# A change to a kernel

A Trainium2 kernel in raw Bass. Each change is traced through the code before it is run; then its result is given, and at the end why.

## The inputs

From the reference program:

~~~python
kernel_name = 'mk_hybrid_d1_jaxref_r8_2a3c00'
~~~

The reference program's inputs, by name, type and shape:

~~~text
L0_attn_a_x: float32 [8, 512, 128]
L0_attn_a_w_qkv: float32 [384, 128]
L0_attn_a_w_proj: float32 [128, 128]
L0_attn_a_b_proj: float32 [128]
L0_attn_b_W_in: float32 [772, 128]
L0_attn_b_conv_w: float32 [512, 4]
L0_attn_b_conv_b: float32 [512]
L0_attn_b_dt_bias: float32 [4]
L0_attn_b_A_log: float32 [4]
L0_attn_b_D: float32 [4]
L0_attn_b_norm_w: float32 [256]
L0_attn_b_W_out: float32 [128, 256]
L0_ffn_scale: float32 [128]
L0_ffn_gate_w: float32 [16, 128]
L0_ffn_gate_b: float32 [16]
L0_ffn_mlp1_w: float32 [16, 256, 128]
L0_ffn_mlp1_b: float32 [16, 256]
L0_ffn_mlp2_w: float32 [16, 128, 128]
L0_ffn_mlp2_b: float32 [16, 128]
~~~

## The kernel

This version passes the check below. Parts that the changes do not touch are left out, as marked.

~~~python
from contextlib import ExitStack
import numpy as np
import concourse.bass as bass
from concourse import mybir
F32 = mybir.dt.float32
F32R = mybir.dt.float32r
BF16 = mybir.dt.bfloat16
ALU = mybir.AluOpType
ACT = mybir.ActivationFunctionType
AX = mybir.AxisListType
P = 128
NB = 8
SEQ = 512
NT = SEQ // P
D = 128
NE = 16
TOPK = 4
I = 128
HEAD = 8
LN_EPS = 1e-5
ALPHA = 1.702
LIMIT = 7.0
CONV_W = 4
NH = 4
HD = 64
DI = NH * HD
NJ = 4
PARTS = 3
PSTEP = 32
LOWEST = -3.0e38
PE_TILES = (0, 1)
DVE_TILES = (2, 3)
def build(nc, x, w_qkv, w_proj, b_proj, W_in, conv_w, conv_b, dt_bias, A_log, Dskip, norm_w, W_out,
          ffn_scale, gate_w, gate_b, mlp1_w, mlp1_b, mlp2_w, mlp2_b, out):
    with ExitStack() as ctx:
        def sb(name, shape, dt=F32):
            return ctx.enter_context(nc.sbuf_tensor(name, shape, dt))
        def sem(name):
            return ctx.enter_context(nc.semaphore(name))
        X = sb("X", [P, NB, NT, D])
        ffn_hi = sb("ffn_hi", [P, NB, SEQ], F32R)
        ffn_lo = sb("ffn_lo", [P, NB, SEQ], F32R)
        route = sb("route", [PARTS * PSTEP, NB, SEQ], BF16)
        ident = sb("ident", [P, P])
# ... lines 45 to 47 left out
        after = sb("after", [P, P])
# ... lines 49 to 54 left out
        vec_row = sb("vec_row", [1, 160])
        scale_col = sb("scale_col", [P, 1])
        w1_rows = sb("w1_rows", [P, NE, D])
        w2_rows = sb("w2_rows", [P, NE, I])
        b1_rows = sb("b1_rows", [NE, 2 * I])
        b2_rows = sb("b2_rows", [PARTS * PSTEP, D])
        a_qk = sb("a_qk", [P, D])
        vpg = sb("vpg", [P, 2 * D + NE])
        wvT, wpT, gateT = vpg[:, 0:D], vpg[:, D:2 * D], vpg[:, 2 * D:]
        vecs = sb("vecs", [P, 160])
        w1_hi = sb("w1_hi", [P, NE, I], F32R)
        w1_lo = sb("w1_lo", [P, NE, I], F32R)
        w2_hi = sb("w2_hi", [P, NE, D], F32R)
        w2_lo = sb("w2_lo", [P, NE, D], F32R)
        b1T = sb("b1T", [P, NE])
        b2_parts = sb("b2_parts", [PARTS * PSTEP, PARTS, D], BF16)
        ln1_st = sb("ln1_st", [P, NT, 6])
        ln1_mv = sb("ln1_mv", [P, NT, 2])
# ... lines 73 to 79 stand in the diff
        t0 = sb("t0", [P, NT, D])
        tT = sb("tT", [P, SEQ])
# ... lines 82 to 87 left out
        in_rows = sb("in_rows", [P, 6, D])
        dt_rows = sb("dt_rows", [NH, D])
        out_rows = sb("out_rows", [P, DI])
        conv_taps = sb("conv_taps", [P, NJ, CONV_W])
        col_rows = sb("col_rows", [NJ + 2, P])
        cols = sb("cols", [P, NJ + 2])
        conv_bias, norm_col = cols[:, 0:NJ], cols[:, NJ:]
        tapT = sb("tapT", [P, len(PE_TILES), CONV_W, P])
        bcT = sb("bcT", [P, len(DVE_TILES), P])
        zT = sb("zT", [P, DI])
        dtT = sb("dtT", [P, NH])
        outT = sb("outT", [P, 2, D])
        skip_diag = sb("skip_diag", [P, 2, P])
        neg_A = sb("neg_A", [P, NH])
        with ExitStack() as stage:
            def own(name, shape, dt=F32):
# ... lines 104 to 111 stand in the diff
            neg_max = own("neg_max", [P, NT])
            row_sum = own("row_sum", [P, NT])
            row_rec = own("row_rec", [P, NT])
        with ExitStack() as stage:
            NR = 4
            act_ring = own("act_ring", [P, 2, SEQ])
            s_ring = own("s_ring", [P, 2, SEQ])
            s_hi = own("s_hi", [P, NR, SEQ], F32R)
            s_lo = own("s_lo", [P, NR, SEQ], F32R)
# ... lines 121 to 126 stand in the diff
            dt_tmp = own("dt_tmp", [P, 7, NT * NH])
# ... lines 128 to 131 left out
            tap_rows = segs
# ... lines 133 to 147 left out
            gT = own("gT", [P, 2, SEQ])
        ps = ctx.enter_context(nc.psum_tensor("ps", [P, 8, 512], F32))
        def bank(i):
            return ps[:, i, :]
# ... lines 152 to 157 stand in the diff
        prep_sb = sem("prep_sb")
        prep2_ps = sem("prep2_ps")
        prep2_sb = sem("prep2_sb")
        prep2_hi = sem("prep2_hi")
        b2_split = sem("b2_split")
        stored = sem("stored")
# ... lines 164 to 168 left out
        VB, VG, VDT, VA, VD = 0, D, D + NE, D + NE + NH, D + NE + 2 * NH
# ... lines 170 to 172 left out
        S1 = {n: sem("attn_" + n) for n in (
            "stats", "aggr", "rstd", "xn", "xnT_ps", "xnT", "q_ps", "q", "v_ps", "v", "scores", "max", "probs",
            "pT_ps", "pT", "o_ps", "rec", "o", "y_ps", "xb", "x1")}
# ... lines 176 to 179 left out
        R1 = router_sems("router1_")
# ... lines 181 to 185 left out
        M = {n: sem("ssm_" + n) for n in (
            "stats", "aggr", "rstd", "xn", "uT_ps", "uT", "cv_ps", "tap", "conv", "raw", "xs", "z_ps", "z_raw", "zs", "dt_ps", "dt_x",
            "dt_m", "dt_u", "log", "dt", "a", "dk_ps", "decay", "ramp", "cb_ps", "cb", "xb_ps", "xb", "seg_ps", "segs",
            "gram", "end", "xw", "st_ps", "state_d", "state", "y_ps", "y_off", "y", "g", "sq", "rms", "gn", "gT_ps",
            "gT", "o_ps", "x")}
        w_ssm = sem("w_ssm")
        taps_ready = sem("taps_ready")
        prep3_ps = sem("prep3_ps")
        prep3_sb = sem("prep3_sb")
        block = ctx.enter_context(nc.Block())
        PREP3 = 9
        PH = len(PE_TILES)
        def wait(eng, s, value):
# ... lines 199 to 219 stand in the diff
        @block.sync
        def _(eng):
            eng.dma_start(X[:, 0, :, :], x[0].rearrange("(p r) d -> p r d", r=NT)).then_inc(x_first, 16)
# ... lines 223 to 231 stand in the diff
            eng.dma_start(b1_rows[:, :], mlp1_b).then_inc(w_ffn, 16)
            eng.dma_start(in_rows[:, :, :], W_in[0:6 * P].rearrange("(m p) d -> p m d", p=P)).then_inc(w_ssm, 16)
            eng.dma_start(dt_rows[:, :], W_in[6 * P:]).then_inc(w_ssm, 16)
            eng.dma_start(out_rows[:, :], W_out).then_inc(w_ssm, 16)
            eng.dma_start(conv_taps[:, :, :], conv_w.rearrange("(j p) w -> p j w", p=P)).then_inc(w_ssm, 16)
            eng.dma_start(col_rows[0:NJ, :], conv_b.rearrange("(j p) -> j p", p=P)).then_inc(w_ssm, 16)
# ... lines 238 to 246 left out
        def _(eng):
# ... lines 248 to 295 left out
            def router_stash(R, b):
                eng.wait_ge(R["t"], b + 1).then_inc(gate_pool, 1)
                eng.wait_ge(R["t_hi"], b + 1).then_inc(gate_pool, 1)
                eng.tensor_tensor(ffn_lo[:, b, :], tT[:, :], ffn_hi[:, b, :].bitcast(F32),
                                  ALU.subtract).then_inc(R["stash"], 1)
            def ln1_chain(b):
                wait(eng, S1["aggr"], NT * b + NT)
                wait(eng, S1["xn"], NT * b)
                eng.tensor_tensor(ln1_ve[:, :], ln1_mv[:, :, 1], eps4[:, :], ALU.add).then_inc(S1["rstd"], 1)
                wait(eng, S1["rstd"], 2 * b + 1)
# ... lines 306 to 324 stand in the diff
                eng.tensor_tensor(ln1_ve[:, :], ln1_mv[:, :, 1], eps4[:, :], ALU.add).then_inc(M["rstd"], 1)
                wait(eng, M["rstd"], 2 * b + 1)
                eng.tensor_tensor(ln1_rs[:, :], ln1_ve[:, :], mhalf4[:, :], ALU.pow).then_inc(M["rstd"], 1)
            def ramps(b, par, c):
# ... lines 329 to 364 left out
            def step(i, odd, first, second, third, fourth):
# ... lines 366 to 385 left out
                if first:
                    ramps(i + 1, 1 - odd, 0)
                    ramps(i + 1, 1 - odd, 1)
                if second:
                    gate(i, odd, 3)
                    rms(i, 3)
# ... lines 392 to 427 stand in the diff
                wait(eng, R["stash"], b)
                eng.activation(tT[:, :], bank(at), ACT.Copy, scale=scale_col[:, 0:1]).then_inc(R["t"], 1)
                eng.wait_ge(R["t"], b + 1).then_inc(gate_act, 1)
                eng.activation(ffn_hi[:, b, :], tT[:, :], ACT.Copy).then_inc(R["t_hi"], 1)
            def router_exp(R, b):
                wait(eng, R["shift"], b + 1)
                wait(eng, R["em"], b)
                eng.activation(rt_tmp[:, 1, :, :], rt_tmp[:, 0, :, :], ACT.Exp).then_inc(R["exp"], 1)
            def router_out(R, b, rt_bank):
# ... lines 437 to 466 stand in the diff
            def split(F, b, e):
                wait(eng, F["s"], NE * b + e + 1)
                wait(eng, F["out"], NE * b + e + 1 - NR)
                wait(eng, F["lo"], NE * b + e + 1 - NR)
# ... lines 471 to 476 stand in the diff
                        eng.activation(act_ring[:, e % 2, :], bank(e % 4), ACT.Silu, bias=b1T[:, e:e + 1],
                                       scale=ALPHA).then_inc(F["act"], 1)
                        if e:
# ... lines 480 to 518 stand in the diff
                wait(eng, M["cv_ps"], NJ * b + k + 1)
                wait(eng, M["xs"], b)
                eng.activation(conv_acc[:, j, :], bank(6 + k), ACT.Identity, bias=conv_bias[:, j:j + 1],
                               scale=conv_taps[:, j, CONV_W - 1:CONV_W]).then_inc(M["tap"], 1)
# ... lines 523 to 638 left out
            with eng.Fori(2, NB) as b:
                ffn(F2, b, False)
            ffn(F2, NB, False, True)
# ... lines 642 to 647 stand in the diff
                for r in range(NT):
                    eng.bn_aggr(ln1_mv[:, r, :], ln1_st[:, r, :]).then_inc(S1["aggr"], 1)
            def xn_out(b):
                wait(eng, S1["rstd"], 2 * b + 2)
                wait(eng, S1["xnT_ps"], b)
# ... lines 653 to 662 stand in the diff
                    wait(eng, S1["probs"], NT * (b - 1) + r + 1)
# ... lines 664 to 680 stand in the diff
                for r in range(NT):
                    eng.bn_stats(rt_st[:, r, :], X[:, b, r, :]).then_inc(R["stats"], 1)
# ... lines 683 to 685 left out
            def router_norm(R, b):
                wait(eng, R["pool"], 9 * b + 9)
                wait(eng, R["t_ps"], b)
                for r in range(NT):
                    eng.tensor_scalar(t0[:, r, :], X[:, b, r, :], rt_mv[:, r, 0:1], rt_small[:, 6, r:r + 1],
                                      ALU.subtract, ALU.mult).then_inc(R["t0"], 1)
                eng.wait_ge(R["t0"], NT * b + NT).then_inc(gate_dve, 1)
                for r in range(NT):
# ... lines 694 to 699 stand in the diff
            def router_top(R, b):
                sh, ex, mk, em, rt, rest = (rt_tmp[:, k, :, :] for k in range(6))
                eng.wait_ge(R["lg"], b + 1).then_inc(gate_dve, 1)
                for r in range(NT):
                    eng.max(top8[:, r, :], logits[:, r, 0:NE]).then_inc(R["max"], 1)
                wait(eng, R["max"], NT * b + NT)
                eng.memset(top8[:, :, TOPK:], LOWEST).then_inc(R["cut"], 1)
                wait(eng, R["exp"], b)
                eng.tensor_tensor(sh, logits[:, :, 0:NE], top8[:, :, 0:1].to_broadcast([P, NT, NE]),
                                  ALU.subtract).then_inc(R["shift"], 1)
                eng.wait_ge(R["cut"], b + 1).then_inc(gate_dve, 1)
                for r in range(NT):
                    eng.match_replace(replaced[:, r, :], top8[:, r, :], logits[:, r, :], LOWEST).then_inc(R["rep"], 1)
                wait(eng, R["rep"], NT * b + NT)
                eng.tensor_tensor(mk, replaced[:, :, 0:NE], logits[:, :, 0:NE], ALU.not_equal).then_inc(R["mask"], 1)
            def router_weights(R, b):
# ... lines 716 to 727 left out
                link(eng.tensor_tensor(rt, em, rt_sum[:, 1, :].unsqueeze(2).to_broadcast([P, NT, NE]), ALU.mult))
# ... lines 729 to 731 left out
# ... lines 732 to 785 stand in the diff
                eng.tensor_tensor(s_lo[:, e % NR, :], s_ring[:, e % 2, :], s_hi[:, e % NR, :].bitcast(F32),
                                  ALU.subtract).then_inc(F["lo"], 1)
            def ffn(F, b, peeled, tail=False):
                for e in range(NE):
                    if e == 9 and (tail or not peeled):
                        wait(eng, F["back"], b)
# ... lines 792 to 804 left out
            eng.wait_ge(prep2_sb, 10)
            ffn(F1, 0, True)
            ffn(F1, 1, False)
# ... lines 808 to 823 stand in the diff
            def ssm_stats(b):
                for r in range(NT):
                    eng.bn_stats(ln1_st[:, r, :], X[:, b, r, :]).then_inc(M["stats"], 1)
# ... lines 827 to 976 left out
            with eng.Fori(2, NB) as b:
                ffn(F2, b, False)
            ffn(F2, NB, False, True)
# ... lines 980 to 1011 stand in the diff
                    wait(eng, S1["probs"], NT * b + r + 1)
# ... lines 1013 to 1032 stand in the diff
                bank_free()
                for r in range(NT):
                    mm = eng.transpose(bank(at)[:, r * P:(r + 1) * P], t0[:, r, :], ident[:, :])
                mm.then_inc(R["t_ps"], 1)
            def router_logits(R, b, lg_bank, bank_free):
                wait(eng, R["t"], b + 1)
                bank_free()
                for r in range(NT):
                    mm = eng.matmul(lg_bank[:, r * NE:(r + 1) * NE], tT[:, r * P:(r + 1) * P], gateT, start=True, stop=True)
                mm.then_inc(R["lg_ps"], 1)
            def router_parts(R, b, rt_bank, bank_free):
                wait(eng, R["lo"], b + 1)
                bank_free()
                for r in range(NT):
# ... lines 1047 to 1083 stand in the diff
                wait(eng, F["lo"], NE * b + e + 1)
                if e == 0:
                    wait(eng, F["acc_sb"], b)
# ... lines 1087 to 1113 left out
            eng.wait_ge(prep2_sb, 10)
            eng.wait_ge(b2_split, 4)
            eng.wait_ge(R1["stash"], NB)
            ffn(F1, 0, True)
            ffn(F1, 1, False)
# ... lines 1119 to 1141 stand in the diff
                wait(eng, M["z_raw"], 2 * b)
                for r in range(NT):
                    mm = eng.transpose(bank(7)[:, r * P:(r + 1) * P], xn[:, r, :], ident[:, :])
                mm.then_inc(M["uT_ps"], 1)
            def project_in(b, k):
# ... lines 1147 to 1169 stand in the diff
                wait(eng, M["a"], b + 1)
                wait(eng, M["state"], (NT - 1) * b)
                a_all = dt_a[:, par, 1, :, :].rearrange("p c h -> p (c h)")
# ... lines 1173 to 1175 left out
            def front(b, par, c):
                n = NT * b + c
                at = slice(c * P, (c + 1) * P)
# ... lines 1179 to 1306 left out
~~~

## The check

Each version is built for the chip and then run in the instruction-level simulator with its race detector on. The run must end, and the outputs must be finite and agree with the reference within bounds. A version can fail by a data race, a semaphore race, a deadlock, NaN or inf, wrong values, a read of memory that it has not written, or a refusal by the build. The simulator fills memory that was never written with NaN and refuses most reads of bytes that still belong to an earlier tile.

## Change 1, to the kernel above

~~~diff
--- before.py
+++ after.py
@@ -73,7 +73,6 @@
         ln1_ve = sb("ln1_ve", [P, NT])
         ln1_rs = sb("ln1_rs", [P, NT])
         xn = sb("xn", [P, NT, D])
-        xnT = sb("xnT", [P, SEQ])
         rt_st = sb("rt_st", [P, NT, 6])
         rt_mv = sb("rt_mv", [P, NT, 2])
         rt_small = sb("rt_small", [P, 9, NT])
@@ -104,8 +103,9 @@
                 return stage.enter_context(nc.sbuf_tensor(name, shape, dt))
             proj_rows = own("proj_rows", [P, D])
             qkv_rows = own("qkv_rows", [P, 3, D])
-            qT = own("qT", [P, SEQ])
-            v = own("v", [P, NT, D])
+            xnT = own("xnT", [P, 2, SEQ])
+            qT = own("qT", [P, 2, SEQ])
+            v = own("v", [P, 2, NT, D])
             probs = own("probs", [P, NT, SEQ])
             probsT = own("probsT", [P, NT, NT, P])
             attn = own("attn", [P, NT, D])
@@ -121,6 +121,7 @@
             acc_sb = own("acc_sb", [P, SEQ])
             b2_rest = own("b2_rest", [PARTS * PSTEP, 2, D])
         with ExitStack() as stage:
+            uT = own("uT", [P, SEQ])
             conv_acc = own("conv_acc", [P, NJ, SEQ])
             xs = own("xs", [P, 2, NJ, SEQ])
             zs = own("zs", [P, 2, NT, DI])
@@ -152,6 +153,7 @@
         x_first = sem("x_first")
         x_rest = sem("x_rest")
         w_attn = sem("w_attn")
+        w_vecs = sem("w_vecs")
         w_ffn = sem("w_ffn")
         consts = sem("consts")
         prep_ps = sem("prep_ps")
@@ -199,21 +201,15 @@
             if isinstance(value, int) and value <= 0:
                 return
             eng.wait_ge(s, value)
-        def skew(eng, step, count=NB):
-            step(-1, True, False, False)
-            step(0, True, True, False)
-            step(1, True, True, True)
-            with eng.Fori(2, count - 1) as i:
-                step(i, True, True, True)
-            step(count - 1, False, True, True)
-            step(count, False, False, True)
-        def skew_pairs(eng, step, count=NB):
+        def skew_pairs(eng, step, count=NB, tail=()):
             for i in range(-1, 3):
                 step(i, i % 2, True, i >= 0, i >= 1, i >= 2)
             with eng.Fori(3, count - 2, 2) as i:
                 step(i, 1, True, True, True, True)
                 step(i + 1, 0, True, True, True, True)
             for i in range(count - 1, count + 2):
+                if tail and i >= count:
+                    tail[i - count]()
                 step(i, i % 2, False, i < count, i <= count, True)
         def least(a, cap):
             return min(a, cap) if isinstance(a, int) else a
@@ -223,9 +219,6 @@
             eng.dma_start(qkv_rows[:, :, :], w_qkv.rearrange("(m p) d -> p m d", p=P)).then_inc(w_attn, 16)
             eng.dma_start(proj_rows[:, :], w_proj).then_inc(w_attn, 16)
             eng.dma_start(gate_rows[:, :], gate_w).then_inc(w_attn, 16)
-            for at, src in ((VB, b_proj), (VG, gate_b), (VDT, dt_bias), (VA, A_log), (VD, Dskip)):
-                eng.dma_start(vec_row[0:1, at:at + src.shape[0]], src.rearrange("(a n) -> a n", a=1)).then_inc(w_attn, 16)
-            eng.dma_start(scale_col[:, :], ffn_scale.rearrange("(p a) -> p a", a=1)).then_inc(w_attn, 16)
             eng.dma_start(X[:, 1:NB, :, :], x[1:NB].rearrange("b (p r) d -> p b r d", r=NT)).then_inc(x_rest, 16)
             eng.dma_start(w1_rows[:, :, :], mlp1_w.rearrange("e (i two) d -> i two e d", two=2)[:, 0]).then_inc(w_ffn, 16)
             eng.dma_start(w2_rows[:, :, :], mlp2_w.rearrange("e h i -> h e i")).then_inc(w_ffn, 16)
@@ -306,19 +299,21 @@
                 eng.tensor_tensor(ln1_rs[:, :], ln1_ve[:, :], mhalf4[:, :], ALU.pow).then_inc(S1["rstd"], 1)
             def add_bias(b):
                 eng.wait_ge(S1["xn"], NT * b + NT).then_inc(gate_pool, 1)
+                if isinstance(b, int) and b == 0:
+                    eng.wait_ge(prep_sb, 3)
                 eng.tensor_tensor(X[:, b, :, :], X[:, b, :, :],
                                   b_proj_all.unsqueeze(1).to_broadcast([P, NT, D]), ALU.add).then_inc(S1["xb"], 1)
             eng.wait_ge(consts, N_CONST)
-            eng.wait_ge(prep_sb, 3)
-            def step(i, first, second, third):
+            def step(i, odd, first, second, third, fourth):
+                if first:
+                    ln1_chain(i + 1)
+                if fourth:
+                    router_stash(R1, i - 2)
                 if third:
                     router_chain(R1, i - 1)
                 if first:
-                    ln1_chain(i + 1)
                     add_bias(i + 1)
-                if third:
-                    router_stash(R1, i - 1)
-            skew(eng, step)
+            skew_pairs(eng, step)
             def ssm_norm(b):
                 wait(eng, M["aggr"], NT * b + NT)
                 wait(eng, M["xn"], NT * b)
@@ -392,36 +387,50 @@
             skew_pairs(eng, step)
         @block.scalar
         def _(eng):
+            for at, src in ((VB, b_proj), (VG, gate_b), (VDT, dt_bias), (VA, A_log), (VD, Dskip)):
+                eng.dma_start(vec_row[0:1, at:at + src.shape[0]], src.rearrange("(a n) -> a n", a=1)).then_inc(w_vecs, 16)
+            eng.dma_start(scale_col[:, :], ffn_scale.rearrange("(p a) -> p a", a=1)).then_inc(w_vecs, 16)
             eng.wait_ge(prep_ps, 1)
             eng.activation(a_qk[:, :], bank(0)[:, 0:D], ACT.Copy, scale=float(HEAD) ** -0.5).then_inc(prep_sb, 1)
             eng.wait_ge(prep_ps, 2)
             eng.activation(vpg[:, :], bank(1)[:, 0:2 * D + NE], ACT.Copy).then_inc(prep_sb, 1)
             eng.wait_ge(prep_ps, 3)
             eng.activation(vecs[:, 0:VEND], bank(2)[:, 0:VEND], ACT.Copy).then_inc(prep_sb, 1)
-            def exps(b):
-                for r in range(NT):
+            def exps(b, rs):
+                for r in rs:
                     wait(eng, S1["max"], NT * b + r + 1)
                     if r == 0:
                         wait(eng, S1["rec"], b)
                     wait(eng, S1["pT_ps"], NT * (b - 1) + r + 1)
                     eng.activation(probs[:, r, :], bank(r), ACT.Exp, bias=neg_max[:, r:r + 1],
                                    accum_out=row_sum[:, r:r + 1]).then_inc(S1["probs"], 1)
-            def pT(b):
-                for r in range(NT):
+            def pT(b, rs):
+                for r in rs:
                     wait(eng, S1["pT_ps"], NT * b + r + 1)
                     wait(eng, S1["o_ps"], b)
                     eng.activation(probsT[:, r, :, :], bank(r).rearrange("k (t q) -> k t q", t=NT),
                                    ACT.Copy).then_inc(S1["pT"], 1)
-            def xnT_out(b):
+            def xnT_out(b, par):
                 wait(eng, S1["xnT_ps"], b + 1)
-                wait(eng, S1["v_ps"], b)
-                wait(eng, S1["scores"], NT * b)
-                eng.activation(xnT[:, :].rearrange("d (p r) -> d r p", r=NT),
+                wait(eng, S1["v_ps"], b - 1)
+                wait(eng, S1["scores"], NT * (b - 1))
+                eng.activation(xnT[:, par, :].rearrange("d (p r) -> d r p", r=NT),
                                bank(4).rearrange("d (r p) -> d r p", r=NT), ACT.Copy).then_inc(S1["xnT"], 1)
-            def v_out(b):
+            def q_out(b, par):
+                wait(eng, S1["q_ps"], b + 1)
+                wait(eng, S1["scores"], NT * (b - 1))
+                eng.activation(qT[:, par, :], bank(4), ACT.Copy).then_inc(S1["q"], 1)
+            def v_out(b, par):
                 wait(eng, S1["v_ps"], b + 1)
-                wait(eng, S1["o_ps"], b)
-                eng.activation(v[:, :, :], bank(6).rearrange("k (t h) -> k t h", t=NT), ACT.Copy).then_inc(S1["v"], 1)
+                wait(eng, S1["o_ps"], b - 1)
+                eng.activation(v[:, par, :, :], bank(6).rearrange("k (t h) -> k t h", t=NT), ACT.Copy).then_inc(S1["v"], 1)
+            def attn_out(b):
+                wait(eng, S1["rec"], b + 1)
+                wait(eng, S1["o_ps"], b + 1)
+                wait(eng, S1["y_ps"], b)
+                for r in range(NT):
+                    eng.activation(attn[:, r, :], bank(5)[:, r * D:(r + 1) * D], ACT.Copy,
+                                   scale=row_rec[:, r:r + 1]).then_inc(S1["o"], 1)
             def router_t(R, b, at):
                 wait(eng, R["t_ps"], b + 1)
                 wait(eng, R["lg_ps"], b)
@@ -437,30 +446,52 @@
                 eng.wait_ge(R["rt_ps"], b + 1).then_inc(gate_act, 1)
                 eng.activation(route[:, b, :], rt_bank.bitcast(BF16)[0:PARTS * PSTEP, 0:SEQ],
                                ACT.Copy).then_inc(R["route"], 1)
-            def step(i, first, second, third):
-                if second:
-                    exps(i)
-                if third:
-                    router_t(R1, i - 1, 6)
-                if second:
-                    pT(i)
-                if first:
-                    xnT_out(i + 1)
-                if third:
-                    router_exp(R1, i - 1)
-                if first:
-                    v_out(i + 1)
-                if third:
-                    router_out(R1, i - 1, bank(4))
-            skew(eng, step)
-            for quad in range(NE // 4):
-                eng.wait_ge(prep2_ps, quad + 1)
-                eng.activation(w1_hi[:, 4 * quad:4 * quad + 4, :], bank(quad).rearrange("d (e i) -> d e i", e=4),
-                               ACT.Copy).then_inc(prep2_hi, 1)
-            for quad in range(NE // 4):
-                eng.wait_ge(prep2_ps, 4 + quad + 1)
-                eng.activation(w2_hi[:, 4 * quad:4 * quad + 4, :], bank(quad).rearrange("i (e h) -> i e h", e=4),
-                               ACT.Copy, scale=(LIMIT + 1.0) / ALPHA).then_inc(prep2_hi, 1)
+            def step(i, odd, first, second, third, fourth):
+                if second:
+                    exps(i, (0, 1))
+                if fourth:
+                    router_t(R1, i - 2, 7)
+                if second:
+                    exps(i, (2, 3))
+                    pT(i, range(NT))
+                if first:
+                    xnT_out(i + 1, 1 - odd)
+                if fourth:
+                    router_exp(R1, i - 2)
+                if first:
+                    q_out(i + 1, 1 - odd)
+                    v_out(i + 1, 1 - odd)
+                if second:
+                    attn_out(i)
+                if fourth:
+                    router_out(R1, i - 2, bank(7))
+            def expert_weights_1():
+                for quad in range(NE // 4):
+                    eng.wait_ge(prep2_ps, quad + 1)
+                    eng.activation(w1_hi[:, 4 * quad:4 * quad + 4, :], bank(quad).rearrange("d (e i) -> d e i", e=4),
+                                   ACT.Copy).then_inc(prep2_hi, 1)
+            def expert_weights_2():
+                for quad in range(NE // 4):
+                    eng.wait_ge(prep2_ps, 4 + quad + 1)
+                    eng.activation(w2_hi[:, 4 * quad:4 * quad + 4, :], bank(quad).rearrange("i (e h) -> i e h", e=4),
+                                   ACT.Copy, scale=(LIMIT + 1.0) / ALPHA).then_inc(prep2_hi, 1)
+                for k in range(PH):
+                    eng.wait_ge(prep3_ps, k + 1)
+                    eng.activation(tapT[:, k, :, :], bank(k).rearrange("d (w c) -> d w c", w=CONV_W),
+                                   ACT.Copy).then_inc(prep3_sb, 1)
+                eng.wait_ge(prep3_ps, PH + 1)
+                eng.activation(bcT[:, :, :], bank(2)[:, 0:2 * P].rearrange("d (j c) -> d j c", j=2),
+                               ACT.Copy).then_inc(prep3_sb, 1)
+                eng.activation(zT[:, :], bank(2)[:, 2 * P:4 * P], ACT.Copy).then_inc(prep3_sb, 1)
+                eng.wait_ge(prep3_ps, PH + 2)
+                eng.activation(dtT[:, :], bank(3)[:, 0:NH], ACT.Copy).then_inc(prep3_sb, 1)
+                eng.activation(cols[:, :], bank(3)[:, NH:NH + NJ + 2], ACT.Copy).then_inc(prep3_sb, 1)
+                eng.wait_ge(prep3_sb, PH + 4)
+                for j in range(2):
+                    eng.activation(outT[:, j, :], bank(3)[:, P * (j + 1):P * (j + 2)], ACT.Copy,
+                                   scale=norm_col[:, j:j + 1]).then_inc(prep3_sb, 1)
+                eng.activation(neg_A[:, :], vecs[:, VA:VA + NH], ACT.Exp).then_inc(prep3_sb, 1)
+            skew_pairs(eng, step, tail=(expert_weights_1, expert_weights_2))
             eng.wait_ge(prep2_ps, 9)
             eng.activation(b1T[:, :], bank(4)[:, 0:NE], ACT.Copy, scale=ALPHA).then_inc(prep2_sb, 1)
             eng.activation(top_col[:, :], limit_col[:, :], ACT.Silu, scale=ALPHA).then_inc(prep2_sb, 1)
@@ -471,6 +502,10 @@
                 eng.activation(s_hi[:, e % NR, :], s_ring[:, e % 2, :], ACT.Copy).then_inc(F["hi"], 1)
             def ffn(F, b, peeled, tail=False):
                 for e in range(NE):
+                    if e == 3 and (tail or not peeled):
+                        wait(eng, F["out"], NE * b)
+                        wait(eng, F["back"], b - 1)
+                        eng.activation(acc_sb[:, :], bank(6), ACT.Copy).then_inc(F["acc_sb"], 1)
                     if not tail:
                         wait(eng, F["h"], NE * b + e + 1)
                         wait(eng, F["s"], NE * b + e + 1 - 2)
@@ -480,39 +515,19 @@
                             split(F, b, e - 1)
                     if e == 0 and (tail or not peeled):
                         split(F, b - 1, NE - 1)
-                    if e == 3 and (tail or not peeled):
-                        wait(eng, F["out"], NE * b)
-                        wait(eng, F["back"], b - 1)
-                        eng.activation(acc_sb[:, :], bank(6), ACT.Copy).then_inc(F["acc_sb"], 1)
             eng.wait_ge(prep2_sb, 10)
             ffn(F1, 0, True)
             ffn(F1, 1, False)
             with eng.Fori(2, NB) as b:
                 ffn(F1, b, False)
             ffn(F1, NB, False, True)
-            for k in range(PH):
-                eng.wait_ge(prep3_ps, k + 1)
-                eng.activation(tapT[:, k, :, :], bank(k).rearrange("d (w c) -> d w c", w=CONV_W),
-                               ACT.Copy).then_inc(prep3_sb, 1)
-            eng.wait_ge(prep3_ps, PH + 1)
-            eng.activation(bcT[:, :, :], bank(2)[:, 0:2 * P].rearrange("d (j c) -> d j c", j=2),
-                           ACT.Copy).then_inc(prep3_sb, 1)
-            eng.activation(zT[:, :], bank(2)[:, 2 * P:4 * P], ACT.Copy).then_inc(prep3_sb, 1)
-            eng.wait_ge(prep3_ps, PH + 2)
-            eng.activation(dtT[:, :], bank(3)[:, 0:NH], ACT.Copy).then_inc(prep3_sb, 1)
-            eng.activation(cols[:, :], bank(3)[:, NH:NH + NJ + 2], ACT.Copy).then_inc(prep3_sb, 1)
-            eng.wait_ge(prep3_sb, PH + 4)
-            for j in range(2):
-                eng.activation(outT[:, j, :], bank(3)[:, P * (j + 1):P * (j + 2)], ACT.Copy,
-                               scale=norm_col[:, j:j + 1]).then_inc(prep3_sb, 1)
-            eng.activation(neg_A[:, :], vecs[:, VA:VA + NH], ACT.Exp).then_inc(prep3_sb, 1)
             eng.wait_ge(prep3_sb, PREP3)
             def u_out(b):
                 wait(eng, M["uT_ps"], b + 1)
                 wait(eng, M["cv_ps"], NJ * b)
                 wait(eng, M["dt_ps"], b)
                 wait(eng, M["z_ps"], 2 * b)
-                eng.activation(xnT[:, :].rearrange("d (p r) -> d r p", r=NT),
+                eng.activation(uT[:, :].rearrange("d (p r) -> d r p", r=NT),
                                bank(7).rearrange("d (r p) -> d r p", r=NT), ACT.Copy).then_inc(M["uT"], 1)
             def conv_first(b, k):
                 j = DVE_TILES[k]
@@ -642,6 +657,8 @@
         @block.vector
         def _(eng):
             def ln1_stats(b):
+                if isinstance(b, int) and b == 1:
+                    eng.wait_ge(x_rest, 16)
                 for r in range(NT):
                     eng.bn_stats(ln1_st[:, r, :], X[:, b, r, :]).then_inc(S1["stats"], 1)
                 eng.wait_ge(S1["stats"], NT * b + NT).then_inc(gate_dve, 1)
@@ -653,10 +670,6 @@
                 for r in range(NT):
                     eng.tensor_scalar(xn[:, r, :], X[:, b, r, :], ln1_mv[:, r, 0:1], ln1_rs[:, r:r + 1],
                                       ALU.subtract, ALU.mult).then_inc(S1["xn"], 1)
-            def q_out(b):
-                wait(eng, S1["q_ps"], b + 1)
-                wait(eng, S1["scores"], NT * b)
-                eng.tensor_copy(qT[:, :], bank(5)).then_inc(S1["q"], 1)
             def maxes(b):
                 for r in range(NT):
                     wait(eng, S1["scores"], NT * b + r + 1)
@@ -664,17 +677,12 @@
                     eng.tensor_reduce(neg_max[:, r:r + 1], bank(r), AX.X, ALU.max, negate=True).then_inc(S1["max"], 1)
             def recip(b):
                 wait(eng, S1["probs"], NT * b + NT)
+                wait(eng, S1["o"], NT * b)
                 eng.reciprocal(row_rec[:, :], row_sum[:, :]).then_inc(S1["rec"], 1)
-            def attn_out(b):
-                wait(eng, S1["rec"], b + 1)
-                wait(eng, S1["o_ps"], b + 1)
-                wait(eng, S1["y_ps"], b)
-                eng.tensor_tensor(attn[:, :, :], bank(7).rearrange("q (r h) -> q r h", r=NT),
-                                  row_rec[:, :].unsqueeze(2).to_broadcast([P, NT, D]), ALU.mult).then_inc(S1["o"], 1)
             def x1_out(b):
                 wait(eng, S1["xb"], b + 1)
                 wait(eng, S1["y_ps"], b + 1)
-                eng.tensor_tensor(X[:, b, :, :], bank(5).rearrange("p (r d) -> p r d", r=NT), X[:, b, :, :],
+                eng.tensor_tensor(X[:, b, :, :], bank(6).rearrange("p (r d) -> p r d", r=NT), X[:, b, :, :],
                                   ALU.add).then_inc(S1["x1"], 1)
             def router_stats(R, b, before):
                 eng.wait_ge(before, b + 1).then_inc(gate_dve, 1)
@@ -694,6 +702,8 @@
                     eng.tensor_scalar(X[:, b, r, :], X[:, b, r, :], rt_small[:, 7, r:r + 1], rt_small[:, 8, r:r + 1],
                                       ALU.mult, ALU.subtract).then_inc(R["xn"], 1)
             def router_lg(R, b, lg_bank):
+                if isinstance(b, int) and b == 0:
+                    eng.wait_ge(prep_sb, 3)
                 wait(eng, R["lg_ps"], b + 1)
                 eng.tensor_tensor(logits[:, :, 0:NE], lg_bank.rearrange("p (r e) -> p r e", r=NT),
                                   gate_b_all.unsqueeze(1).to_broadcast([P, NT, NE]), ALU.add).then_inc(R["lg"], 1)
@@ -732,54 +742,57 @@
                 link(eng.tensor_tensor(rest, rt, hi, ALU.subtract))
                 link(eng.tensor_copy(mid, rest))
                 eng.tensor_tensor(lo, rest, mid, ALU.subtract).then_inc(R["lo"], 1)
-            eng.wait_ge(prep_sb, 3)
             eng.wait_ge(consts, N_CONST)
             eng.wait_ge(x_first, 16)
-            def step(i, first, second, third):
+            def step(i, odd, first, second, third, fourth):
+                if first:
+                    ln1_stats(i + 1)
+                if second:
+                    maxes(i)
+                if first:
+                    xn_out(i + 1)
                 if third:
+                    x1_out(i - 1)
                     router_stats(R1, i - 1, S1["x1"])
                 if second:
-                    maxes(i)
+                    recip(i)
+                if fourth:
+                    router_lg(R1, i - 2, bank(7)[:, 0:NT * NE])
+                    router_top(R1, i - 2)
+                    router_weights(R1, i - 2)
                 if third:
                     router_norm(R1, i - 1)
-                if first:
-                    if isinstance(i, int) and i == 0:
-                        eng.wait_ge(x_rest, 16)
-                    ln1_stats(i + 1)
-                if second:
-                    recip(i)
-                if first:
-                    xn_out(i + 1)
-                if third:
-                    router_lg(R1, i - 1, bank(7)[:, 0:NT * NE])
-                    router_top(R1, i - 1)
-                if second:
-                    attn_out(i)
-                if first:
-                    q_out(i + 1)
-                if third:
-                    router_weights(R1, i - 1)
-                if second:
-                    x1_out(i)
-            skew(eng, step)
-            for quad in range(NE // 4):
-                eng.wait_ge(prep2_hi, quad + 1)
-                eng.tensor_tensor(w1_lo[:, 4 * quad:4 * quad + 4, :], bank(quad).rearrange("d (e i) -> d e i", e=4),
-                                  w1_hi[:, 4 * quad:4 * quad + 4, :].bitcast(F32), ALU.subtract).then_inc(prep2_sb, 1)
-            for quad in range(NE // 4):
-                eng.wait_ge(prep2_hi, 4 + quad + 1)
-                eng.scalar_tensor_tensor(out=w2_lo[:, 4 * quad:4 * quad + 4, :],
-                                         in0=bank(quad).rearrange("i (e h) -> i e h", e=4), scalar=(LIMIT + 1.0) / ALPHA,
-                                         in1=w2_hi[:, 4 * quad:4 * quad + 4, :].bitcast(F32), op0=ALU.mult,
-                                         op1=ALU.subtract).then_inc(prep2_sb, 1)
-            eng.wait_ge(w_ffn, 96)
-            eng.tensor_copy(b2_parts[:, 0, :], b2_rows[:, :]).then_inc(b2_split, 1)
-            eng.wait_ge(b2_split, 1)
-            eng.tensor_tensor(b2_rest[:, 0, :], b2_rows[:, :], b2_parts[:, 0, :], ALU.subtract).then_inc(b2_split, 1)
-            eng.wait_ge(b2_split, 2)
-            eng.tensor_copy(b2_parts[:, 1, :], b2_rest[:, 0, :]).then_inc(b2_split, 1)
-            eng.wait_ge(b2_split, 3)
-            eng.tensor_tensor(b2_parts[:, 2, :], b2_rest[:, 0, :], b2_parts[:, 1, :], ALU.subtract).then_inc(b2_split, 1)
+            def expert_weights_1():
+                for quad in range(NE // 4):
+                    eng.wait_ge(prep2_hi, quad + 1)
+                    eng.tensor_tensor(w1_lo[:, 4 * quad:4 * quad + 4, :], bank(quad).rearrange("d (e i) -> d e i", e=4),
+                                      w1_hi[:, 4 * quad:4 * quad + 4, :].bitcast(F32), ALU.subtract).then_inc(prep2_sb, 1)
+            def expert_weights_2():
+                for quad in range(NE // 4):
+                    eng.wait_ge(prep2_hi, 4 + quad + 1)
+                    eng.scalar_tensor_tensor(out=w2_lo[:, 4 * quad:4 * quad + 4, :],
+                                             in0=bank(quad).rearrange("i (e h) -> i e h", e=4), scalar=(LIMIT + 1.0) / ALPHA,
+                                             in1=w2_hi[:, 4 * quad:4 * quad + 4, :].bitcast(F32), op0=ALU.mult,
+                                             op1=ALU.subtract).then_inc(prep2_sb, 1)
+                eng.wait_ge(w_ffn, 96)
+                eng.tensor_copy(b2_parts[:, 0, :], b2_rows[:, :]).then_inc(b2_split, 1)
+                eng.wait_ge(b2_split, 1)
+                eng.tensor_tensor(b2_rest[:, 0, :], b2_rows[:, :], b2_parts[:, 0, :], ALU.subtract).then_inc(b2_split, 1)
+                eng.wait_ge(b2_split, 2)
+                eng.tensor_copy(b2_parts[:, 1, :], b2_rest[:, 0, :]).then_inc(b2_split, 1)
+                eng.wait_ge(b2_split, 3)
+                eng.tensor_tensor(b2_parts[:, 2, :], b2_rest[:, 0, :], b2_parts[:, 1, :], ALU.subtract).then_inc(b2_split, 1)
+                eng.wait_ge(w_ssm, 96)
+                for k, j in enumerate(PE_TILES):
+                    for w in range(CONV_W):
+                        eng.tensor_scalar(tap_rows[:, k, w, :], in_rows[:, 2 + j, :], conv_taps[:, j, w:w + 1], None,
+                                          ALU.mult).then_inc(taps_ready, 1)
+                for j in range(2):
+                    eng.tensor_tensor(skip_diag[:, j, :].rearrange("c (h p) -> c h p", h=2),
+                                      ident[:, :].rearrange("c (h p) -> c h p", h=2),
+                                      vecs[:, VD + 2 * j:VD + 2 * j + 2].unsqueeze(2).to_broadcast([P, 2, HD]),
+                                      ALU.mult).then_inc(taps_ready, 1)
+            skew_pairs(eng, step, tail=(expert_weights_1, expert_weights_2))
             def split(F, b, e):
                 wait(eng, F["hi"], NE * b + e + 1)
                 wait(eng, F["out"], NE * b + e + 1 - NR)
@@ -808,16 +821,6 @@
             with eng.Fori(2, NB) as b:
                 ffn(F1, b, False)
             ffn(F1, NB, False, True)
-            eng.wait_ge(w_ssm, 96)
-            for k, j in enumerate(PE_TILES):
-                for w in range(CONV_W):
-                    eng.tensor_scalar(tap_rows[:, k, w, :], in_rows[:, 2 + j, :], conv_taps[:, j, w:w + 1], None,
-                                      ALU.mult).then_inc(taps_ready, 1)
-            for j in range(2):
-                eng.tensor_tensor(skip_diag[:, j, :].rearrange("c (h p) -> c h p", h=2),
-                                  ident[:, :].rearrange("c (h p) -> c h p", h=2),
-                                  vecs[:, VD + 2 * j:VD + 2 * j + 2].unsqueeze(2).to_broadcast([P, 2, HD]),
-                                  ALU.mult).then_inc(taps_ready, 1)
             eng.wait_ge(prep3_sb, PREP3)
             eng.tensor_scalar(neg_A[:, :], neg_A[:, :], -1.0, None, ALU.mult).then_inc(taps_ready, 1)
             eng.wait_ge(F1["x"], NB)
@@ -980,32 +983,32 @@
         @block.tensor
         def _(eng):
             eng.wait_ge(consts, N_CONST + 1)
-            eng.wait_ge(w_attn, 9 * 16)
+            eng.wait_ge(w_attn, 3 * 16)
             eng.matmul(bank(0)[:, 0:D], qkv_rows[:, 0, :], qkv_rows[:, 1, :], start=True, stop=True).then_inc(prep_ps, 1)
             eng.transpose(bank(1)[:, 0:D], qkv_rows[:, 2, :], ident[:, :])
             eng.transpose(bank(1)[:, D:2 * D], proj_rows[:, :], ident[:, :])
             eng.transpose(bank(1)[:, 2 * D:2 * D + NE], gate_rows[:, :], ident[0:NE, 0:NE]).then_inc(prep_ps, 1)
+            eng.wait_ge(w_vecs, 6 * 16)
             eng.matmul(bank(2)[:, 0:VEND], ones[0:1, :], vec_row[0:1, 0:VEND], start=True, stop=True).then_inc(prep_ps, 1)
             eng.wait_ge(prep_sb, 3)
-            def scores(b):
+            def scores(b, par):
                 wait(eng, S1["q"], b + 1)
                 wait(eng, S1["pT"], NT * b)
                 for r in range(NT):
-                    eng.matmul(bank(r), qT[:, r * P:(r + 1) * P], xnT[:, :], start=True,
+                    eng.matmul(bank(r), qT[:, par, r * P:(r + 1) * P], xnT[:, par, :], start=True,
                                stop=True).then_inc(S1["scores"], 1)
             def xn_turn(b):
                 wait(eng, S1["xn"], NT * b + NT)
-                wait(eng, R1["route"], b - 2)
+                wait(eng, S1["q"], b)
                 for r in range(NT):
                     mm = eng.transpose(bank(4)[:, r * P:(r + 1) * P], xn[:, r, :], ident[:, :])
                 mm.then_inc(S1["xnT_ps"], 1)
-            def qv(b):
+            def qv(b, par):
                 wait(eng, S1["xnT"], b + 1)
+                eng.matmul(bank(4), a_qk[:, :], xnT[:, par, :], start=True, stop=True).then_inc(S1["q_ps"], 1)
                 wait(eng, S1["x1"], b - 1)
-                eng.matmul(bank(5), a_qk[:, :], xnT[:, :], start=True, stop=True).then_inc(S1["q_ps"], 1)
-                wait(eng, R1["t"], b - 1)
                 for t in range(NT):
-                    mm = eng.matmul(bank(6)[:, t * D:(t + 1) * D], xnT[:, t * P:(t + 1) * P], wvT, start=True, stop=True)
+                    mm = eng.matmul(bank(6)[:, t * D:(t + 1) * D], xnT[:, par, t * P:(t + 1) * P], wvT, start=True, stop=True)
                 mm.then_inc(S1["v_ps"], 1)
             def p_turn(b):
                 for r in range(NT):
@@ -1013,20 +1016,21 @@
                     for t in range(NT):
                         mm = eng.transpose(bank(r)[:, t * P:(t + 1) * P], probs[:, r, t * P:(t + 1) * P], ident[:, :])
                     mm.then_inc(S1["pT_ps"], 1)
-            def pv(b):
+            def pv(b, par, rs):
                 wait(eng, S1["v"], b + 1)
-                wait(eng, R1["lg"], b)
-                for r in range(NT):
+                wait(eng, S1["o"], NT * b)
+                for r in rs:
                     wait(eng, S1["pT"], NT * b + r + 1)
                     for t in range(NT):
-                        mm = eng.matmul(bank(7)[:, r * D:(r + 1) * D], probsT[:, r, t, :], v[:, t, :],
+                        mm = eng.matmul(bank(5)[:, r * D:(r + 1) * D], probsT[:, r, t, :], v[:, par, t, :],
                                         start=(t == 0), stop=(t == NT - 1))
-                mm.then_inc(S1["o_ps"], 1)
+                    if r == NT - 1:
+                        mm.then_inc(S1["o_ps"], 1)
             def project(b):
-                wait(eng, S1["o"], b + 1)
-                wait(eng, S1["q"], least(b + 2, NB))
-                for r in range(NT):
-                    mm = eng.matmul(bank(5)[:, r * D:(r + 1) * D], attn[:, r, :], wpT, start=True, stop=True)
+                wait(eng, S1["o"], NT * b + NT)
+                wait(eng, S1["v"], least(b + 2, NB))
+                for r in range(NT):
+                    mm = eng.matmul(bank(6)[:, r * D:(r + 1) * D], attn[:, r, :], wpT, start=True, stop=True)
                 mm.then_inc(S1["y_ps"], 1)
             def router_turn(R, b, at, bank_free):
                 wait(eng, R["t0"], NT * b + NT)
@@ -1047,37 +1051,55 @@
                     mm = eng.transpose(rt_bank.bitcast(BF16)[0:PARTS * PSTEP, r * P:(r + 1) * P],
                                        rt_parts[:, r, :, :].rearrange("p g e -> p (g e)"), ident_b[:, :])
                 mm.then_inc(R["rt_ps"], 1)
-            def step(i, first, second, third):
-                if second:
-                    scores(i)
+            def step(i, odd, first, second, third, fourth):
+                if second:
+                    scores(i, odd)
                 if third:
-                    router_turn(R1, i - 1, 6, lambda: wait(eng, S1["v"], least(i + 1, NB)))
+                    project(i - 1)
+                if fourth:
+                    router_turn(R1, i - 2, 7, lambda: wait(eng, R1["route"], i - 2))
                 if second:
                     p_turn(i)
                 if first:
                     xn_turn(i + 1)
-                if third:
-                    router_logits(R1, i - 1, bank(7), lambda: wait(eng, S1["o"], i))
-                if second:
-                    pv(i)
-                if first:
-                    qv(i + 1)
-                if second:
-                    project(i)
-                if third:
-                    router_parts(R1, i - 1, bank(4), lambda: wait(eng, S1["xnT"], least(i + 2, NB)))
-            skew(eng, step)
-            eng.wait_ge(w_ffn, 96)
-            eng.wait_ge(S1["pT"], NT * NB)
-            for quad in range(NE // 4):
-                for k in range(4):
-                    mm = eng.transpose(bank(quad)[:, k * P:(k + 1) * P], w1_rows[:, 4 * quad + k, :], ident[:, :])
-                mm.then_inc(prep2_ps, 1)
-            for quad in range(NE // 4):
-                eng.wait_ge(prep2_sb, quad + 1)
-                for k in range(4):
-                    mm = eng.transpose(bank(quad)[:, k * P:(k + 1) * P], w2_rows[:, 4 * quad + k, :], ident[:, :])
-                mm.then_inc(prep2_ps, 1)
+                if fourth:
+                    router_logits(R1, i - 2, bank(7), lambda: None)
+                if second:
+                    pv(i, odd, (0, 1))
+                if first:
+                    qv(i + 1, 1 - odd)
+                if second:
+                    pv(i, odd, (2, 3))
+                if fourth:
+                    router_parts(R1, i - 2, bank(7), lambda: wait(eng, R1["lg"], i - 1))
+            def expert_weights_1():
+                eng.wait_ge(w_ffn, 96)
+                eng.wait_ge(S1["pT"], NT * NB)
+                for quad in range(NE // 4):
+                    for k in range(4):
+                        mm = eng.transpose(bank(quad)[:, k * P:(k + 1) * P], w1_rows[:, 4 * quad + k, :], ident[:, :])
+                    mm.then_inc(prep2_ps, 1)
+            def expert_weights_2():
+                for quad in range(NE // 4):
+                    eng.wait_ge(prep2_sb, quad + 1)
+                    for k in range(4):
+                        mm = eng.transpose(bank(quad)[:, k * P:(k + 1) * P], w2_rows[:, 4 * quad + k, :], ident[:, :])
+                    mm.then_inc(prep2_ps, 1)
+                eng.wait_ge(taps_ready, PH * CONV_W)
+                eng.wait_ge(prep2_sb, NE // 2)
+                for k in range(PH):
+                    for w in range(CONV_W):
+                        mm = eng.transpose(bank(k)[:, w * P:(w + 1) * P], tap_rows[:, k, w, :], ident[:, :])
+                    mm.then_inc(prep3_ps, 1)
+                for k, j in enumerate((2 + DVE_TILES[0], 2 + DVE_TILES[1], 0, 1)):
+                    mm = eng.transpose(bank(2)[:, k * P:(k + 1) * P], in_rows[:, j, :], ident[:, :])
+                mm.then_inc(prep3_ps, 1)
+                eng.transpose(bank(3)[:, 0:NH], dt_rows[:, :], ident[0:NH, 0:NH])
+                eng.transpose(bank(3)[:, NH:NH + NJ + 2], col_rows[:, :], ident[0:NJ + 2, 0:NJ + 2])
+                for j in range(2):
+                    mm = eng.transpose(bank(3)[:, (j + 1) * P:(j + 2) * P], out_rows[:, j * P:(j + 1) * P], ident[:, :])
+                mm.then_inc(prep3_ps, 1)
+            skew_pairs(eng, step, tail=(expert_weights_1, expert_weights_2))
             eng.wait_ge(R1["route"], NB)
             eng.transpose(bank(4)[:, 0:NE], b1_rows[:, 0:2 * I:2], ident[0:NE, 0:NE]).then_inc(prep2_ps, 1)
             def ffn_out(F, b, e):
@@ -1119,23 +1141,10 @@
             with eng.Fori(2, NB) as b:
                 ffn(F1, b, False)
             ffn(F1, NB, False, True)
-            eng.wait_ge(taps_ready, PH * CONV_W)
             eng.wait_ge(F1["act"], NE * NB)
             eng.wait_ge(F1["s"], NE * NB)
             eng.wait_ge(F1["acc_sb"], NB)
             eng.wait_ge(F1["x"], NB)
-            for k in range(PH):
-                for w in range(CONV_W):
-                    mm = eng.transpose(bank(k)[:, w * P:(w + 1) * P], tap_rows[:, k, w, :], ident[:, :])
-                mm.then_inc(prep3_ps, 1)
-            for k, j in enumerate((2 + DVE_TILES[0], 2 + DVE_TILES[1], 0, 1)):
-                mm = eng.transpose(bank(2)[:, k * P:(k + 1) * P], in_rows[:, j, :], ident[:, :])
-            mm.then_inc(prep3_ps, 1)
-            eng.transpose(bank(3)[:, 0:NH], dt_rows[:, :], ident[0:NH, 0:NH])
-            eng.transpose(bank(3)[:, NH:NH + NJ + 2], col_rows[:, :], ident[0:NJ + 2, 0:NJ + 2])
-            for j in range(2):
-                mm = eng.transpose(bank(3)[:, (j + 1) * P:(j + 2) * P], out_rows[:, j * P:(j + 1) * P], ident[:, :])
-            mm.then_inc(prep3_ps, 1)
             eng.wait_ge(prep3_sb, PREP3)
             def u_turn(b):
                 wait(eng, M["xn"], NT * b + NT)
@@ -1147,23 +1156,23 @@
                 wait(eng, M["uT"], b + 1)
                 if k == 0:
                     wait(eng, R2["t"], b - 2)
-                eng.matmul(bank(6 + k), bcT[:, k, :], xnT[:, :], start=True, stop=True).then_inc(M["cv_ps"], 1)
+                eng.matmul(bank(6 + k), bcT[:, k, :], uT[:, :], start=True, stop=True).then_inc(M["cv_ps"], 1)
             def conv(b, k):
                 wait(eng, M["conv"], 6 * b + 3 * (k + 1))
                 for s in range(CONV_W):
-                    mm = eng.matmul(bank(6 + k)[:, s:], tapT[:, k, CONV_W - 1 - s, :], xnT[:, 0:SEQ - s],
+                    mm = eng.matmul(bank(6 + k)[:, s:], tapT[:, k, CONV_W - 1 - s, :], uT[:, 0:SEQ - s],
                                     start=(s == 0), stop=(s == CONV_W - 1), skip_group_check=True)
                 mm.then_inc(M["cv_ps"], 1)
             def z_proj(b, k):
                 wait(eng, M["raw"], 2 * b + k + 1)
                 for c in range(2):
-                    mm = eng.matmul(bank(6 + k)[:, c * DI:(c + 1) * DI], xnT[:, (2 * k + c) * P:(2 * k + c + 1) * P], zT[:, :],
+                    mm = eng.matmul(bank(6 + k)[:, c * DI:(c + 1) * DI], uT[:, (2 * k + c) * P:(2 * k + c + 1) * P], zT[:, :],
                                     start=True, stop=True)
                 mm.then_inc(M["z_ps"], 1)
             def dt_proj(b):
                 wait(eng, M["state"], (NT - 1) * (b - 1) + 1)
                 for c in range(NT):
-                    mm = eng.matmul(bank(4)[:, c * NH:(c + 1) * NH], xnT[:, c * P:(c + 1) * P], dtT[:, :],
+                    mm = eng.matmul(bank(4)[:, c * NH:(c + 1) * NH], uT[:, c * P:(c + 1) * P], dtT[:, :],
                                     start=True, stop=True)
                 mm.then_inc(M["dt_ps"], 1)
             def decay_sums(b, par):
~~~

### Trace

1. Hunks in order.
- Buffers: the shared `xnT` goes. Stage 1 gains two-slot `xnT`, `qT`, `v`; stage 3 gains `uT` at its head.
- `w_vecs` is new, and `skew` is replaced by `skew_pairs` with `tail`.
- Sync: six small DMAs move to the scalar queue on `w_vecs`.
- Pool: new order; `prep_sb` wait only in `add_bias(0)`.
- Scalar: takes `q_out` and `attn_out` (`o` now +4 per b); router lags by 2 on bank 7; expert weights and prep3 move into tails; the `acc_sb` copy moves ahead of the `h` wait at e == 3.
- Vector: loses those two; y is read from bank 6; taps and `skip_diag` move into the tail.
- PE: banks are xnT/q 4, pv 5, v/y 6, router 7; prep3 transposes move before F1. SSM reads `uT`.

2. Trips. `skew_pairs` gives static i = -1, 0, 1, 2, then a loop with i = 3, 5 covering 3 to 6, then 7, 8, 9. Step -1 has odd = 1, so slot `1 - odd` = 0 holds b = 0. Step 6 (odd 0) fills slot 1 for b = 7, and step 7 reads slot 1. Step 8 runs third and fourth (b = 7 and 6); step 9 runs fourth (b = 7). Every b is covered once.

3. Loads. PE waits `w_attn` 48 (three DMAs) and `w_vecs` 96 (six). Is `scale_col` ready for `router_t(0)`? PE raises `prep_ps` to 3 only after `w_vecs` 96, and scalar waits for 3. Of the `vecs` readers, `add_bias(0)` and `router_lg(0)` each wait `prep_sb` 3, with static b (i = -1 and i = 2). `X[:, 1]` is guarded in `ln1_stats(1)` at i = 0, also static.

4. Slots. `xnT_out(b)` waits `v_ps` b-1 and `scores` 4(b-1), so the qv and scores of b-2 are finished. `q_out` waits `scores` 4(b-1); `v_out` waits `o_ps` b-1. For b = 2 these are 1, 4 and 1, exactly batch 0 complete, whose slot is reused.

5. Bank 4. `xn_turn(b)` waits `q` b, so q(b-1) has been read. `qv` writes q only after `xnT` b+1. The next user after the phase is the b1 transpose; `scores(7)` already waited `q` 8.

6. Bank 6. `project(b)` waits `v` at `least(b + 2, NB)`: for b = 0 it needs 2, given by `v_out(1)` in scalar step 0. For b = 7 it is capped at 8. `qv(b)` writes v after `x1` b-1: qv(2) needs 1, given by `x1_out(0)`. qv(1) has no effective `x1` wait; does it overwrite v(0) too soon? `pv(0, ..., (0, 1))` stands before it on PE and waits `v` 1.

7. Bank 5. `pv(b)` waits `o` 4b, so all four reads of b-1 are done. Rows 0, 1 and rows 2, 3 are separate groups, each finished before the next starts, and the qv between them writes banks 4 and 6. `o_ps` rises after row 3. `attn_out` waits `y_ps` b for the old `attn`; `recip` waits `o` 4b for the old `row_rec`.

8. Bank 7. The turn of i-2 waits `route` i-2; logits wait `t` i-1; parts wait `lg` i-1 and `lo` i-1. Each write follows the last read of the previous content. `tT` is held by the `lg_ps` and `stash` waits in `router_t`.

9. Deadlock, middle trip i = 4. PE: scores(4) needs `q` 5 from step 3; project(3) needs `o` 16 and `v` 5, both from step 3; turn(2) needs t0 from vector's step 3 and `route` 2. Scalar: exps(4, 0..1), then router_t(2) after that turn. p_turn(4) needs exps 2, 3, which follow. xn_turn(5) needs vector `xn_out(5)`, which follows maxes(4). Logits(2), pv rows 0, 1 after pT, qv(5) after `x1` 4: `x1_out(3)` needs project(3) only. Scalar router_exp(2) needs `shift`; vector reaches it after `recip(4)`, whose probs are done. parts(2) needs `lo`, which needs exp. Pool: ln1_chain(5), stash(2), chain(3), add_bias(5). No cycle.

10. Tail. PE transposes w1 after `pT` 32; ew2 waits `prep2_sb` 1 to 4 from vector's ew1, then `taps_ready` 8 and `prep2_sb` 8 (4 + 4). Can scalar's two `prep2_sb` increments meet that 8? They need `prep2_ps` 9, which PE raises afterwards. `prep3_sb`: 2 + 2 + 2 + 2 + 1 = 9 = PREP3; the inner wait for PH + 4 = 6 sees the first six. Vector ew2 waits `prep2_hi` 5 to 8, given by scalar from `prep2_ps` 5 to 8. Steps 8 and 9 stand in the same place on each of the three engines, and Pool has no tail work.

11. Do F1's writes to banks 0 to 3 overtake scalar's prep3 reads? PE waits `prep2_sb` 10, and the last two come from scalar activations queued behind all those reads. The Trainium skill's TensorE page states that ScalarE's queue is strict FIFO; the same order holds for `route` NB, from `router_out(7)`.

12. Aliases. Stage 1: proj 0-512, qkv to 2048, xnT to 6144, qT to 10240, v to 14336, probs to 22528, probsT to 30720, attn to 32768. Stage 2: `b2_rest` at 26624-27648, over probsT, written in vector's ew2. Vector passed `x1_out(7)`, which waits `y_ps` 8 from project(7), after pv(7) on PE, whose matmuls complete in order. Stage 3: uT 2048, conv_acc to 10240, xs to 26624, zs to 34816, then dt_tmp; `segs` is defined in omitted lines after it. So `tap_rows` lies above stages 1 (about 32.9 KB) and 2, and early taps clobber nothing live.

13. `prep3_sb` 9 no longer implies that F1 is over. PE keeps its waits on F1 `act`, `s`, `acc_sb`, `x` before `u_turn`; vector keeps `F1["x"]` NB. `u_out(0)` waits `uT_ps`, so `uT` over `act_ring`, and conv_acc and xs over `s_hi` and `acc_sb`, come after F1. Pool's lines there are omitted. Space: persistent -2048, stage 3 +2048, net zero where stage 3 is largest.

14. `acc_sb` at e == 3 now waits `out` 16b before act(b, 3). Does out(b-1, 15) need act(b, 3)? Its hi was issued at e == 0. Its lo must precede s(b, 1) because `s_ring` has two slots. h(b, k) needs at most act(b, k-4) for its bank. PE's exact order is omitted; h(b, 7) or later ahead of that output would block, and nothing printed shows it.

15. Operands. `ACT.Copy` with a per-partition scale AP reading PSUM is the form `router_t` uses. Pool touches no PSUM.

16. Weighing. No fault appears in the printed lines. The riskiest new access is the early prep3 traffic through banks 0 to 3 ahead of F1, closed by `eng.wait_ge(prep2_sb, 10)`; next is `b2_rest` over probsT, closed by `wait(eng, S1["y_ps"], b + 1)`. The forecast is a pass, with residual risk in omitted FFN and Pool lines.

Verdict before the run: it passes the check (chance of passing: 87 in 100).

### Result

The version passed the check.

## Why change 1 passed

A near version failed with a data race:

~~~text
PsumBankConflict: PSUM bank conflict (core 0): PE WRITE(ps) and the earlier DVE READ(ps) both use PSUM bank 5, partitions 0-31, and nothing orders them: the earlier instruction is DVE instruction #46 and engine PE is only synchronized with DVE instructions through #45.
Prior Instruction I-3155 : DVE TensorTensor wait:S[attn_y_ps]>=1 out=[dt.float32@X_set:[[4096, 128], [1, 512]]] in=[dt.float32@ps_set+2560:[[4096, 128], [1, 512]], dt.float32@X_set:[[4096, 128], [1, 512]]] op=AluOpType.add  update:S[attn_x1]++1
[cut]
~~~

From that version to this one:

~~~diff
--- before.py
+++ after.py
@@ -683,5 +683,5 @@
                 wait(eng, S1["xb"], b + 1)
                 wait(eng, S1["y_ps"], b + 1)
-                eng.tensor_tensor(X[:, b, :, :], bank(5).rearrange("p (r d) -> p r d", r=NT), X[:, b, :, :],
+                eng.tensor_tensor(X[:, b, :, :], bank(6).rearrange("p (r d) -> p r d", r=NT), X[:, b, :, :],
                                   ALU.add).then_inc(S1["x1"], 1)
             def router_stats(R, b, before):
~~~

The change gives bank 5 to `pv` and puts the projection in bank 6, with v. The easiest break is a reader left on the old bank. `project` now writes `bank(6)[:, r * D:(r + 1) * D]`, and `x1_out` reads `bank(6)`. Its read is closed against the next v by `wait(eng, S1["x1"], b - 1)` in `qv`. Before `project`, `wait(eng, S1["v"], least(b + 2, NB))` keeps v intact until it is copied.

Bank 5 needs no `x1` wait, because its only reader is `attn_out` on the scalar queue, covered by `wait(eng, S1["o"], NT * b)` in `pv`.

The near version differs only in `x1_out`, which reads `bank(5)`. Its message names a DVE add waiting `attn_y_ps` >= 1, so b = 0, as the earlier read, and a PE write to bank 5 ordered only through DVE instruction #45, not #46. The PE instruction is cut; likely it is `pv(1, ...)`, which waits `v` 2, `o` 4 and `pT`, none of which follows `x1_out(0)`. The first wait on `x1` 1 stands later, in `qv(2)`, after rows 0 and 1.

The deciding rule, from the message and the PSUM skill page, is that two engines' accesses to one bank and quadrant must be ordered.

On a chip. No chip run of this version is shown, and a pass in the simulator leaves that open.

The trace in hindsight. The forecast was right. Steps 6 and 7 decided it: the `x1` and `v` waits for bank 6, the `o` wait for bank 5. That y is read from bank 6 stands only in step 1; step 6 uses it without quoting the read, the one place where the near version breaks. Step 16 ranks the prep3 traffic as riskiest and leaves this read out.

One figure is off. Step 12 says stage 1 ends at "about 32.9 KB"; with three 16-byte tiles after 32768 it ends at about 32.8 KB, and its conclusion stands. Step 9 says that `x1_out(3)` needs project(3) only; it also waits `xb` 4, given by `add_bias(3)` in Pool's step 2, so no cycle follows.

Step 12 places `segs` in left-out lines, step 13 has Pool's lines left out, and step 14 rests on the left-out PE order in `ffn`. The pass settles the step 14 doubt of a deadlock in the simulator only.

To carry over. When PSUM results move between banks, check for each producer that its reader names the new bank, and that the next writer of each bank is ordered after the read by the engine that now reads it, by a wait on that engine's semaphore or on one that follows from it.
